# A change to a kernel

A Trainium2 kernel in raw Bass. Each change is traced through the code before it is run; then its result is given, and at the end why.

## The inputs

From the reference program:

~~~python
kernel_name = 'mk_decoder_postln_d4_seqx_r8_3918d8'
~~~

The reference program's inputs, by name, type and shape:

~~~text
x: float32 [8, 128, 256]
ctx_2048: float32 [8, 128, 256]
mask_BxS2_bk0: bool [8, 128]
L0_attn_w_qkv: float32 [3072, 256]
L0_attn_w_proj: float32 [256, 2048]
L0_xattn_Wq: float32 [512, 256]
L0_xattn_Wk: float32 [256, 64]
L0_xattn_Wv: float32 [256, 64]
L0_xattn_Wsk: float32 [256, 64]
L0_xattn_Wsv: float32 [256, 64]
L0_xattn_Wo: float32 [256, 256]
L0_ffn_weight: float32 [256, 256]
L0_ffn_lora_A: float32 [8, 16, 256]
L0_ffn_lora_B: float32 [8, 256, 16]
L0_ffn_router_w: float32 [8, 256]
L1_attn_Wq: float32 [256, 2048]
L1_attn_Wk: float32 [256, 2048]
L1_attn_Wv: float32 [256, 2048]
L1_attn_Wo: float32 [2048, 256]
L1_attn_lambda_init: float32 [16]
L1_xattn_gamma: float32 []
L1_ffn_gate_w: float32 [32, 256]
L1_ffn_Wg: float32 [32, 256, 96]
L1_ffn_Wu: float32 [32, 256, 96]
L1_ffn_Wd: float32 [32, 96, 256]
L1_ffn_cWg: float32 [16, 256, 128]
L1_ffn_cWu: float32 [16, 256, 128]
L1_ffn_cWd: float32 [16, 128, 256]
L2_attn_Wq: float32 [256, 256]
L2_attn_bq: float32 [256]
L2_attn_Wk: float32 [256, 256]
L2_attn_bk: float32 [256]
L2_attn_Wv: float32 [256, 256]
L2_attn_bv: float32 [256]
L2_attn_Wo: float32 [256, 256]
L2_attn_bo: float32 [256]
L2_xattn_w: float32 [256]
L2_xattn_u: float32 [256]
L2_ffn_Wg: float32 [16, 256]
L2_ffn_W1: float32 [16, 176, 256]
L2_ffn_W2: float32 [16, 256, 176]
L2_ffn_W3: float32 [16, 176, 256]
L2_ffn_W1s: float32 [352, 256]
L2_ffn_W2s: float32 [256, 352]
L2_ffn_W3s: float32 [352, 256]
L3_attn_in_proj_w: float32 [256, 1024]
L3_attn_conv_w: float32 [512, 1, 4]
L3_attn_conv_b: float32 [512]
L3_attn_x_proj_w: float32 [512, 160]
L3_attn_dt_proj_w: float32 [128, 512]
L3_attn_dt_proj_b: float32 [512]
L3_attn_out_proj_w: float32 [512, 256]
L3_attn_A_log: float32 [512, 16]
L3_attn_D_param: float32 [512]
L3_ffn_gate_w: float32 [8, 256]
L3_ffn_w1: float32 [8, 128, 256]
L3_ffn_w2: float32 [8, 256, 128]
L3_ffn_w3: float32 [8, 128, 256]
L3_ffn_sw1: float32 [128, 256]
L3_ffn_sw2: float32 [256, 128]
L3_ffn_sw3: float32 [128, 256]
~~~

## The kernel

This version passes the check below. Parts that the changes do not touch are left out, as marked.

~~~python
from collections import namedtuple
from contextlib import ExitStack
import numpy as np
import concourse.bass as bass
from concourse import mybir
F32 = mybir.dt.float32
F32R = mybir.dt.float32r
BF16 = mybir.dt.bfloat16
U16 = mybir.dt.uint16
U8 = mybir.dt.uint8
ALU = mybir.AluOpType
ACT = mybir.ActivationFunctionType
# ... lines 13 to 62 left out
        for src, k0, n, col in segs:
# ... lines 64 to 70 left out
    for part in range(3):
# ... lines 72 to 85 left out
VPIECES = ((1, 0, 32, 0, 0, 0), (0, 0, 32, 0, 32, 0), (1, 0, 64, 0, 64, 1), (0, 0, 64, 1, 0, 1), (1, 0, 64, 1, 64, 2),
# ... lines 87 to 93 left out
        self.sem, self.base = sem, base
    def at(self, n):
        return self.sem, (self.base + n if n > 0 else 0)
class Engine:
    def __init__(self, e, sem):
        self.e, self.sem, self.n, self.seen = e, sem, 0, {}
    def wait_ge(self, sem, value):
        if value > self.seen.get(sem, 0):
            self.seen[sem] = value
            self.e.wait_ge(sem, value)
# ... lines 104 to 112 left out
    def tt(self, o, a, b, op):
        return self.e.tensor_tensor(o, a, b, op)
# ... lines 115 to 118 left out
    def st3(self, o, a, s, b, op0, op1):
        return self.e.scalar_tensor_tensor(out=o, in0=a, scalar=s, in1=b, op0=op0, op1=op1)
# ... lines 121 to 124 left out
def build(nc, A, out):
    with ExitStack() as ctx:
        def sb(name, shape, dt=F32):
# ... lines 128 to 131 left out
        Y = sb("Y", [128, 8, 256])
        XT = sb("XT", [128, 2, 1024])
        CX = sb("CX", [128, 8, 256])
        CT = sb("CT", [128, 2, 1024])
# ... lines 136 to 147 left out
        with nc.sbuf_tensor("R1", [128, 12288], F32R) as R1:
# ... lines 149 to 152 left out
        banks = [ctx.enter_context(nc.psum_tensor(f"ps{i}", [128, 512], F32))[:, :] for i in range(8)]
        class Room:
            def __init__(self, *regions):
                self.left = [[t, 0, size] for t, size in regions]
            def take(self, n, dt=F32):
                w = n if dt != BF16 else (n + 1) // 2
                for r in self.left:
                    if r[1] + w <= r[2]:
                        a = r[0][:, r[1]:r[1] + w]
                        r[1] += w
                        return a.bitcast(dt) if dt == BF16 else a
                raise ValueError("no room")
            def ring(self, k, n):
                return [self.take(n) for _ in range(k)]
# ... lines 167 to 170 left out
        def stage(**counts):
            made = {}
            for name, n in counts.items():
                if name not in sems:
                    sems[name], sent[name] = sem("s_" + name), 0
                made[name] = Signal(sems[name], sent[name])
                sent[name] += n
            return namedtuple("Stage", made)(**made)
# ... lines 179 to 181 left out
        s_q = [sem(f"s_q{i}") for i in range(6)]
        s_k = [sem(f"s_k{i}") for i in range(3)]
        s_b = [sem(f"s_b{i}") for i in range(3)]
        s_sh, s_table = [sem(f"s_sh{i}") for i in range(3)], sem("s_table")
        sq = nc.dram_tensor("sq", (2, 2, 16, 8, 3, 512), F32).ap()
        shd = nc.dram_tensor("shd", (48, 1024), F32).ap()
        sk = nc.dram_tensor("sk", (2, 2, 8, 8, 3, 512), F32).ap()
        def smc(n):
            return sm[:, SM[n][0]:SM[n][1]]
        def cfc(n):
            return cf[:, CF[n][0]:CF[n][1]]
# ... lines 193 to 205 left out
        def four(i):
            return slice(512 * i, 512 * (i + 1))
# ... lines 208 to 220 left out
        N = {}
# ... lines 222 to 226 left out
        def need_xt(e, l, b):
            if l == 0:
                e.wait_ge(s_x, 16)
            else:
                e.wait_ge(*N[l - 1].xt.at(b + 1))
# ... lines 232 to 239 left out
        def dve_add(e, l, b, src, base=None, scalar=None):
# ... lines 241 to 289 left out
        def dve_soft(e, bank, E, m, n, w, done):
            s3 = bank[:, 0:n * w].rearrange("p (n w) -> p n w", n=n)
            e3 = E[:, 0:n * w].rearrange("p (n w) -> p n w", n=n)
            e.red(m[:, 0:n], s3, ALU.max).then_inc(e.sem, e.up())
            e.settle()
            e.tt(e3, s3, m[:, 0:n].unsqueeze(2).broadcast_to([128, n, w]), ALU.subtract).then_inc(done.sem, 1)
        def pe_turn(e, E, T, n=4):
# ... lines 297 to 299 left out
        class GroupedAttention:
            def __init__(self, l):
# ... lines 302 to 313 left out
                self.T = T = stage(xh=8, xs=8, wh=12, wl=12, worked=112, taken_a=24, taken_d=80, scored=32, softed=32,
                                   exped=32, rowed=32, scaled=32, turned=32, copied=32, valued=32, gathered=32)
# ... lines 316 to 370 left out
            def pe_job(self, e, job):
# ... lines 372 to 389 left out
                else:
                    x, g, h, n = job
                    _, o, part = self.parts(g)[0 if x == "q" else 1]
                    size = 512 if x == "q" else 256
                    e.wait_ge(*T.wl.at(part + 1))
# ... lines 395 to 400 left out
            def pe_scores(self, e, i):
# ... lines 402 to 417 left out
                t.then_inc(T.scored.sem, 1)
            def pe(self, e):
# ... lines 420 to 422 left out
                for i in range(36):
                    if 0 <= i - 4:
# ... lines 425 to 429 left out
                        e.wait_ge(*T.copied.at(j + 1))
                        O = banks[4 + (2 * j + 1) % 3]
# ... lines 432 to 434 left out
                        t.then_inc(T.valued.sem, 1)
                    if 0 <= i - 3 < 32:
# ... lines 437 to 439 left out
                        pe_turn(e, self.E[j % 4], banks[4 + 2 * j % 3]).then_inc(T.turned.sem, 1)
# ... lines 441 to 449 left out
            def dve_job(self, e, job):
# ... lines 451 to 462 left out
                elif not self.by_act(job):
                    x, g, h, n = job
                    e.wait_ge(*T.worked.at(self.place[job] + 1))
                    to = self.q[g % 2][:, 1024 * h:1024 * (h + 1)] if x == "q" else self.k[g // 2 % 2]
                    e.e.tensor_copy(to[:, four(n)], k).then_inc(T.taken_d.sem, 1)
            def dve(self, e):
# ... lines 469 to 472 left out
                for i in range(36):
                    if 0 <= i - 2 < 32:
                        j = i - 2
                        r = self.r[j % 3]
                        e.wait_ge(*T.exped.at(j + 1))
# ... lines 478 to 481 left out
                    if i < 32:
                        e.wait_ge(*T.scored.at(i + 1))
                        e.wait_ge(*T.turned.at(i - 3))
# ... lines 485 to 492 left out
            def act_split(self, e, g):
                T = self.T
                for src, o, part in self.parts(g):
# ... lines 496 to 498 left out
                    e.e.copy(self.half(self.WH, o, 2 * src.shape[2]), src).then_inc(T.wh.sem, 1)
            def act_job(self, e, job):
# ... lines 501 to 504 left out
                if job[0] == "v":
                    _, g, t0 = job
                    e.e.copy(self.v[g // 2 % 2][:, 128 * t0:128 * (t0 + 4)], k).then_inc(T.taken_a.sem, 1)
                else:
                    x, g, h, n = job
                    to = self.q[g % 2][:, 1024 * h:1024 * (h + 1)]
                    e.e.copy(to[:, four(n)], k).then_inc(T.taken_a.sem, 1)
            def act(self, e):
# ... lines 513 to 517 left out
                for i in range(36):
                    if 0 <= i - 4:
                        j = i - 4
                        g, b = divmod(j, 4)
                        e.wait_ge(*T.valued.at(j + 1))
                        if g >= 2:
                            e.wait_ge(*T.worked.at(self.place["o", g - 2, 7] + 1))
                        src = banks[4 + (2 * j + 1) % 3].rearrange("p (x h s c) -> p x h s c", x=2, h=2, s=8)
                        o3 = self.o[g % 2].rearrange("p (h n) -> p h n", h=2)
                        for h in range(2):
                            to = o3[:, h, :].rearrange("p (s m x c) -> p m x s c", s=8, m=4, x=2)[:, b]
# ... lines 529 to 531 left out
                    if 0 <= i - 3 < 32:
                        j = i - 3
                        e.wait_ge(*T.turned.at(j + 1))
                        e.wait_ge(*T.valued.at(j - 1))
                        e.e.copy(self.P[j % 2], banks[4 + 2 * j % 3]).then_inc(T.copied.sem, 1)
                    if i < 32:
                        E = self.E[i % 4]
                        e.wait_ge(*T.softed.at(i + 1))
                        e.act(E, E, ACT.Exp, scale=self.scale).then_inc(T.exped.sem, 1)
# ... lines 541 to 546 left out
            def pool(self, e):
                T = self.T
                def split(g):
                    for src, o, part in self.parts(g):
                        n = 2 * src.shape[2]
                        e.wait_ge(*T.wh.at(part + 1))
                        if g:
                            e.wait_ge(*T.worked.at(self.place[self.products(g - 1)[-1]] + 1))
                        e.tt(self.half(self.WL, o, n), src, self.half(self.WH, o, n), ALU.subtract).then_inc(T.wl.sem, 1)
                split(0)
                for i in range(34):
                    if 0 <= i - 2:
# ... lines 559 to 561 left out
                        e.tt(e3, e3, self.r[j % 3].unsqueeze(2).broadcast_to([128, 4, 128]),
                             ALU.mult).then_inc(T.scaled.sem, 1)
                    if i % 4 == 0 and i < 28:
                        split(i // 4 + 1)
                for b in range(8):
# ... lines 567 to 602 stand in the diff
                return self.VP[b % 2].rearrange("p (g c j e) -> p g c j e", g=8, c=4, j=4)
            def pe(self, e):
                T, l = self.T, self.l
                work = banks[0]
# ... lines 607 to 609 left out
                def queries(p, s, k):
                    n, t0, t1 = self.PARTS[p]
                    for c in range(4):
                        t = e.mm(k[:, 0:t1 - t0], self.wq[:, c, tok(s)],
                                 (CT if c < 2 else XT)[:, c % 2, 512 * n + t0:512 * n + t1], c == 0, c == 3)
                    t.then_inc(T.wproj.sem, 1)
                def keys(p, i, k):
                    n, t0, t1 = self.PARTS[p]
                    src = XT if i == 0 else CT
                    for c in range(2):
                        t = e.mm(k[0:64, 0:t1 - t0], self.wkv[:, 2 * i, c, :], src[:, c, 512 * n + t0:512 * n + t1], c == 0,
                                 c == 1)
                    t.then_inc(T.wproj.sem, 1)
                for p in range(2):
# ... lines 624 to 651 stand in the diff
                        for c in range(2):
                            t = e.mm(k[:, 64 * i:64 * (i + 1)], src[:, c, tok(b)], self.wkv[:, 2 * i + 1, c, :], c == 0, c == 1)
                    t.then_inc(T.vproj.sem, 1)
                def scores(v):
# ... lines 656 to 664 stand in the diff
                            m = e.mm(banks[2 + x][:, col:col + mems * n], self.Q4[r:r + 24, s, 4 * B + j, :],
                                     self.K4[r:r + 24, 0:mems, s, 128 * B + k0:128 * B + k0 + n], True, True)
                    m.then_inc(T.scored.sem, 1)
                def values(u):
# ... lines 669 to 676 stand in the diff
                            m = e.mm(O[64 * x:64 * x + 36, tok(t)], v4[:, 2 * t + x, c, :], self.P[(2 * u + x) % 4][:, tok(c)],
                                     c == 0, c == 3)
                    m.then_inc(T.valued.sem, 1)
                def upright(b, hf):
                    if hf:
                        e.wait_ge(*T.divided.at(2 * b + 1))
# ... lines 683 to 690 stand in the diff
                        t = e.e.transpose(work[:, 36 * x:36 * (x + 1)], self.OU[b % 2][r, tok(x)], ident[r, r])
                    t.then_inc(T.upright.sem, 1)
                vals(0)
                for v in range(41):
# ... lines 695 to 714 stand in the diff
                        upright(B - 2, 1)
                    if t4 == 1 and 2 <= B <= 9:
                        b = B - 2
                        e.wait_ge(*T.divided.at(2 * b + 2))
                        for j in range(4):
                            t = tp(e, work[0:64, tok(j)], self.OB[b % 2][:, 64 * j:64 * (j + 1)])
                        t.then_inc(T.oturned.sem, 1)
                    if t4 == 2 and 2 <= B <= 9:
                        b = B - 2
                        e.wait_ge(*T.ocopied.at(b + 1))
                        for h in range(4):
                            t = e.mm(work[:, 0:256], self.AO[0:64, tok(h)], self.wo[0:64, h, :], h == 0, h == 3)
                        t.then_inc(T.wout.sem, 1)
                    if t4 == 0 and 3 <= B <= 10:
                        b = B - 3
                        e.wait_ge(*T.vcopied.at(min(b + 4, 8)))
                        pe_turn_state(e, l, b)
            def dve(self, e):
                T, l = self.T, self.l
                for x in range(2):
# ... lines 735 to 775 stand in the diff
                    e.wait_ge(*T.upright.at(2 * b + hf + 1))
                    e.e.reciprocal(rc3, o4[:, :, :, 8]).then_inc(e.sem, e.up())
                    e.settle()
                    if hf == 0:
                        e.wait_ge(*T.oturned.at(b - 1))
                    ob = self.OB[b % 2].rearrange("p (j x h d) -> p j x h d", j=4, x=4, h=2)[:, :, :, hf, :]
                    for j in range(4):
                        t = e.tt(ob[:, j], o4[:, :, j, 0:8], rc3[:, :, j].unsqueeze(2).broadcast_to([128, 4, 8]), ALU.mult)
                    t.then_inc(T.divided.sem, 1)
                for i in range(81):
                    B, t8 = divmod(i, 8)
                    if t8 == 0 and 3 <= B <= 10:
                        dve_norm(e, l, B - 3)
                    if t8 == 0 and 2 <= B <= 9:
                        divide(B - 2, 0)
                    if t8 == 2 and 2 <= B <= 9:
                        divide(B - 2, 1)
                    if t8 == 6 and 2 <= B <= 9:
                        e.wait_ge(*T.wout.at(B - 1))
# ... lines 795 to 818 stand in the diff
                    e.wait_ge(s_al, 16)
                    e.st3(E, banks[2 + i % 2], float(1.0 / np.sqrt(np.float32(8))), alibi[:, t8, :], ALU.mult,
                          ALU.add).then_inc(T.biased.sem, 1)
                    e.wait_ge(*T.biased.at(i + 1))
                    e.wait_ge(*T.exped.at(i - 3))
                    e.red(m[:, 0:1], E[:, 0:64], ALU.max, negate=True)
# ... lines 825 to 901 stand in the diff
                        e.wait_ge(*T.vproj.at(1))
# ... lines 903 to 909 stand in the diff
                                t = e.act(E[:, c0:c0 + n], E[:, c0:c0 + n], ACT.Exp, bias=m[:, j:j + 1])
                            t.then_inc(T.exped.sem, 1)
                    if 0 <= v - 1 < 32:
                        for j in (2 * v - 2, 2 * v - 1):
# ... lines 914 to 929 stand in the diff
                    if t4 == 1 and 2 <= B <= 9:
                        b = B - 2
                        e.wait_ge(*T.oturned.at(b + 1))
                        e.wait_ge(*T.wout.at(b))
                        e.e.copy(self.AO.rearrange("p (h j q) -> p h j q", h=4, j=4)[0:64],
                                 banks[0][0:64, :].rearrange("p (j h q) -> p h j q", j=4, h=4)).then_inc(T.ocopied.sem, 1)
                    if t4 == 0 and 3 <= B <= 10:
                        act_copy_state(e, l, B - 3)
            def pool(self, e):
                T, l = self.T, self.l
                need_room(e, l)
# ... lines 941 to 976 stand in the diff
                room = Room((AR0, 11312), (AR2, 5120))
                rounded = Room((R2, 7168))
                self.q = room.ring(2, 2048)
                self.k = room.ring(2, 2048)
                self.v = room.ring(2, 2048)
                self.o = room.ring(2, 256)
                self.P = room.ring(2, 256)
                self.E = room.ring(5, 512)
                self.m = room.ring(3, 4)
                self.r = room.ring(3, 4)
                self.lam = room.take(16)
                self.T = T = stage(xh=8, xs=8, wh=24, wl=24, worked=160, taken_a=64, taken_d=88, scored=64, biased=64, maxed=64,
                                   exped=64, rowed=64, scaled=64, joined=64, turned=64, copied=64, valued=64, gathered=64, lam=1)
                self.X = Halves(l, T, rounded.take(2048), rounded.take(2048))
                self.WH, self.WL = rounded.take(1536), rounded.take(1536)
# ... lines 992 to 996 left out
                for job in order:
                    if job[0] == "o" and job[1] >= 56:
                        self.emptied[job] = N[l].added.at(job[1] - 56 + 1)
# ... lines 1000 to 1023 left out
            def part(self, z, i):
# ... lines 1025 to 1066 left out
            def pe_scores(self, e, i):
# ... lines 1068 to 1073 left out
                e.wait_ge(*T.biased.at(i - 1))
# ... lines 1075 to 1079 left out
                t.then_inc(T.scored.sem, 1)
            def pe(self, e):
# ... lines 1082 to 1084 left out
                for i in range(70):
                    if i >= 6:
                        self.pe_job(e, ("o", i - 6))
                    if 0 <= i - 5 < 64:
# ... lines 1089 to 1093 left out
                        e.wait_ge(*T.copied.at(j + 1))
                        e.wait_ge(*T.gathered.at(j))
                        O = banks[5]
# ... lines 1097 to 1099 left out
                        t.then_inc(T.valued.sem, 1)
                    if 0 <= i - 4 < 64:
                        j = i - 4
                        e.wait_ge(*T.joined.at(j + 1))
                        e.wait_ge(*T.copied.at(j))
                        pe_turn(e, self.E[j % 5], banks[4], 2).then_inc(T.turned.sem, 1)
# ... lines 1106 to 1109 left out
                    if i >= 63:
                        e.wait_ge(*T.biased.at(64))
                        pe_turn_state(e, self.l, i - 63)
                pe_turn_state(e, self.l, 7)
            def dve_job(self, e, job):
# ... lines 1115 to 1126 left out
                elif not self.by_act(job):
                    x, g, h, n = job
                    e.wait_ge(*T.worked.at(self.place[job] + 1))
                    to = (self.q if x == "q" else self.k)[g % 2][:, 1024 * h:1024 * (h + 1)]
                    e.e.tensor_copy(to[:, four(n)], k).then_inc(T.taken_d.sem, 1)
            def dve(self, e):
# ... lines 1133 to 1143 left out
                for i in range(70):
# ... lines 1145 to 1153 left out
                    if 0 <= i - 2 < 64:
# ... lines 1155 to 1157 left out
                        e.wait_ge(*T.exped.at(j + 1))
# ... lines 1159 to 1165 left out
                    if i < 64:
                        E, m = self.E[i % 5], self.m[i % 3]
                        e.wait_ge(*T.scored.at(i + 1))
                        e.wait_ge(*T.turned.at(i - 4))
                        e.wait_ge(*T.exped.at(i - 2))
# ... lines 1171 to 1173 left out
                        t.then_inc(T.biased.sem, 1)
                        e.wait_ge(*T.biased.at(i + 1))
                        e.red(m, E.rearrange("p (h w) -> p h w", h=4), ALU.max, negate=True).then_inc(T.maxed.sem, 1)
# ... lines 1177 to 1180 left out
            def act_split(self, e, g):
                T = self.T
                for i, src in enumerate(self.parts(g)):
# ... lines 1184 to 1186 left out
                    e.e.copy(self.part(self.WH, i), src).then_inc(T.wh.sem, 1)
            def act_job(self, e, job):
# ... lines 1189 to 1192 left out
                if job[0] == "v":
                    _, g, t0 = job
                    e.e.copy(self.v[g % 2][:, 256 * t0:256 * (t0 + 2)], k).then_inc(T.taken_a.sem, 1)
                else:
                    x, g, h, n = job
                    to = (self.q if x == "q" else self.k)[g % 2][:, 1024 * h:1024 * (h + 1)]
                    e.e.copy(to[:, four(n)], k).then_inc(T.taken_a.sem, 1)
            def act(self, e):
# ... lines 1201 to 1207 left out
                for i in range(70):
                    if 0 <= i - 5 < 64:
                        j = i - 5
                        e.wait_ge(*T.valued.at(j + 1))
                        e.wait_ge(*T.worked.at(self.place["o", j - 2] + 1 if j >= 2 else 0))
                        e.e.copy(self.o[j % 2], banks[5][:, 0:256]).then_inc(T.gathered.sem, 1)
                    if 0 <= i - 4 < 64:
                        j = i - 4
                        e.wait_ge(*T.turned.at(j + 1))
                        e.wait_ge(*T.valued.at(j - 1))
                        e.e.copy(self.P[j % 2], banks[4][:, 0:256]).then_inc(T.copied.sem, 1)
                    if i < 64:
                        E = self.E[i % 5]
                        e.wait_ge(*T.maxed.at(i + 1))
                        for x in range(4):
                            t = e.act(E[:, tok(x)], E[:, tok(x)], ACT.Exp, bias=self.m[i % 3][:, x:x + 1])
                        t.then_inc(T.exped.sem, 1)
# ... lines 1225 to 1231 left out
            def pool(self, e):
                T = self.T
                def split(g):
                    for i, src in enumerate(self.parts(g)):
# ... lines 1236 to 1238 left out
                        e.tt(self.part(self.WL, i), src, self.part(self.WH, i), ALU.subtract).then_inc(T.wl.sem, 1)
# ... lines 1240 to 1380 left out
        class ColumnAttention:
            def __init__(self, l):
# ... lines 1383 to 1391 left out
                self.T = stage(parity=1, zeroed=3, ones=2, vplaced=8, keyed=8, scored=32, maxed=64, exped=64, turned=32,
                               copied=64, valued=8, lifted=8, shared=8)
# ... lines 1394 to 1397 left out
            def pe_values(self, e, b, part):
                T, O, P = self.T, banks[6], self.pairs(b)
# ... lines 1400 to 1490 left out
            def pool(self, e):
# ... lines 1492 to 1495 left out
                for b in range(11):
# ... lines 1497 to 1509 left out
                    if b < 8:
                        e.wait_ge(*T.valued.at(b - 1))
                        for h in range(2):
                            to = self.values(b)[:, :, h, :].rearrange("p c (s h d) -> p c s h d", h=2, d=16)[:, :, :, h, :]
# ... lines 1514 to 1837 left out
        class RotaryAttention:
            def __init__(self, l, after):
# ... lines 1840 to 1850 left out
                self.T = stage(ones=1, made=24, taken=24, roped=8, keyed=16, scored=32, maxed=32, exped=32, turned=32,
                               copied=32, valued=32, divided=8, upright=8, lifted=8, biased=8, wout=8)
# ... lines 1853 to 2018 left out
            def pool(self, e):
# ... lines 2020 to 2028 left out
                def keys(m):
                    b, c = divmod(m, 2)
                    e.wait_ge(*T.roped.at(4 * (b // 4) + 4))
                    e.wait_ge(*T.scored.at(2 * m - 6))
                    e.tt(self.KB[m % 4].rearrange("p (h n) -> p h n", h=8),
                         self.k3[:, c, tok(b)].unsqueeze(1).broadcast_to([128, 8, 128]),
                         cfc("bm16").unsqueeze(2).broadcast_to([128, 8, 128]), ALU.mult).then_inc(T.keyed.sem, 1)
# ... lines 2036 to 2054 left out
        class WeightedKeyValues:
# ... lines 2056 to 2075 left out
            def dve_past(self, e, b):
                T, o = self.T, self.by_half(self.past)
                turned = self.by_half(state_bank(self.l - 1))
# ... lines 2079 to 2166 left out
        class Mamba:
# ... lines 2168 to 2352 left out
            def dve_squares(self, e, b):
                T, rm, sq = self.T, self.rm[b], self.sq[b]
# ... lines 2355 to 2731 left out
        at, place = 0, {}
# ... lines 2733 to 2801 left out
def kt(a):
# ... lines 2803 to 2893 left out
def kernel(**inputs):
# ... lines 2895 to 2897 left out
    arrays, A = {}, {}
    for name, a in pack(inputs).items():
        arrays[f"in_{name}"] = a
        A[name] = nc.dram_tensor(f"in_{name}", a.shape, mybir.dt.from_np(a.dtype), kind="ExternalInput").ap()
# ... lines 2902 to 2905 left out
~~~

## The check

Each version is built for the chip and then run in the instruction-level simulator with its race detector on. The run must end, and the outputs must be finite and agree with the reference within bounds. A version can fail by a data race, a semaphore race, a deadlock, NaN or inf, wrong values, a read of memory that it has not written, or a refusal by the build. The simulator fills memory that was never written with NaN and refuses most reads of bytes that still belong to an earlier tile.

## Change 1, to the kernel above

~~~diff
--- before.py
+++ after.py
@@ -567,36 +567,41 @@
                     pool_rstd(e, self.l, b)
         class WindowAttention:
             PARTS = ((0, 0, 128), (0, 128, 512), (1, 0, 512))
+            PIECES = (slice(0, 4), slice(4, 8), slice(8, 11))
             def __init__(self, l):
                 self.l = l
                 self.k0 = first_chunk[l]
                 room = Room((AR0, 11312))
                 rounded = Room((R1, 12288))
                 self.qt = room.ring(2, 1024)
-                self.kt = room.ring(2, 1024)
-                self.A, self.B = room.take(2048), room.take(2048)
-                self.Y = Y[:, :, :].rearrange("p b n -> p (b n)")
+                Z, self.KK = room.take(2048), room.take(2048)
+                self.ql = [Z[:, 0:1024], room.take(1024)]
+                self.kt = [room.take(1024), self.KK[:, 0:1024]]
+                self.kl = [Z[:, 1024:2048], self.KK[:, 1024:2048]]
                 Qg, Kg = rounded.take(8 * 1024), rounded.take(4 * 1024)
                 self.VP = room.ring(2, 8 * 4 * 36)
                 self.m = room.ring(4, 4)
                 self.RC = room.ring(2, 32)
                 self.AO = room.take(512)
-                self.qt3 = [b.rearrange("p (c n) -> p c n", c=2) for b in self.qt]
-                self.kt3 = [b.rearrange("p (c n) -> p c n", c=2) for b in self.kt]
+                self.q2 = [[b.bitcast(F32R).rearrange("p (c n) -> p c n", c=2) for b in z] for z in (self.qt, self.ql)]
+                self.k2 = [[b.bitcast(F32R).rearrange("p (c n) -> p c n", c=2) for b in z] for z in (self.kt, self.kl)]
                 self.Q4 = Qg.rearrange("p (s k n) -> p s k n", s=2, n=128)
                 self.K4 = Kg.rearrange("p (i s n) -> p i s n", i=2, s=2)
                 W0 = W[:, self.k0 % 3, :]
                 W1 = W[:, (self.k0 + 1) % 3, :]
                 self.E = [W0[:, 2560 + 512 * i:3072 + 512 * i] for i in range(3)] + [W1[:, 3088:3600]]
-                self.P = [W1[:, 1040 + 512 * i:1552 + 512 * i] for i in range(4)]
-                self.VT = [self.qt[0][:, 128 * i:128 * (i + 1)] for i in range(2)]
+                self.P = [W1[:, 1040 + 512 * i:1552 + 512 * i] for i in (3, 2, 1, 0)]
+                Y2 = Y[:, :, :].rearrange("p b n -> p (b n)")
+                self.stages = {(0, 0): Y2[:, 1536:2048], (0, 1): self.P[3], (1, 0): Y2[:, 0:1536], (1, 1): self.KK[:, 0:1536],
+                               (2, 0): Z, (2, 1): Z}
+                self.VT = [W1[:, 3600 + 128 * i:3728 + 128 * i] for i in range(2)]
                 self.OB = [self.qt[0][:, 256 * i:256 * (i + 1)] for i in (1, 2)]
-                self.OU = [self.kt[1][:, four(i)] for i in range(2)]
+                self.OU = [self.kt[0][:, four(i)] for i in range(2)]
                 self.wq = W0[:, 0:1024].rearrange("p (c n) -> p c n", c=4)
                 self.wkv = W0[:, 1024:1536].rearrange("p (i c n) -> p i c n", i=4, c=2)
                 self.wo = W0[:, 1536:2560].rearrange("p (h n) -> p h n", h=4)
-                self.T = stage(zeroed=2, wproj=12, qcopied=6, kcopied=6, phi=9, plo=9, vproj=8, vcopied=8,
-                               vplaced=8, scored=32, biased=64, maxed=64, exped=64, turned=64, copied=64, valued=32,
+                self.T = stage(zeroed=2, wproj=12, high=12, low=12, qfirst=1, qplaced=5, kfirst=1, kplaced=2, vproj=8, vcopied=8,
+                               vplaced=24, scored=32, biased=64, maxed=64, exped=64, turned=64, copied=64, valued=32,
                                lifted=8, upright=16, divided=16, oturned=8, ocopied=8, wout=8)
                 released[self.k0] = self.T.wout.at(8)
             def vp(self, b):
@@ -624,28 +629,25 @@
                     for b in range(1) if p == 0 else range(1, 4):
                         need_xt(e, l, b)
                     for s in range(2):
-                        queries(p, s, banks[4 * p + s])
+                        queries(p, s, self.product_bank(p, s))
                     for i in range(2):
                         if p == i == 1:
                             need_xt(e, l, 7)
-                        keys(p, i, banks[4 * p + 2 + i])
-                def last_part(x):
-                    if x == 0:
+                        keys(p, i, self.product_bank(p, 2 + i))
+                def last_third(x):
+                    if x == 1:
                         e.wait_ge(*T.vcopied.at(1))
-                        for b in range(4, 8):
-                            need_xt(e, l, b)
-                    e.wait_ge(*T.qcopied.at(4 + min(x, 2)))
-                    e.wait_ge(*T.kcopied.at(4 + max(x - 2, 0)))
+                    e.wait_ge(*T.low.at(7 + x))
                     if x < 2:
-                        queries(2, x, work)
+                        queries(2, x, self.product_bank(2, x))
                     else:
-                        keys(2, x - 2, work)
+                        keys(2, x - 2, self.product_bank(2, x))
                 def vals(b):
                     k = work[:, 0:128] if b == 0 else banks[7][:, 256:384]
                     if b == 0:
-                        e.wait_ge(*T.qcopied.at(1))
+                        e.wait_ge(*T.low.at(1))
                     else:
-                        e.wait_ge(*T.kcopied.at(4))
+                        e.wait_ge(*T.low.at(8))
                         e.wait_ge(*T.vcopied.at(b))
                         e.wait_ge(*N[l].xt.at(b - 3))
                     for i, src in ((0, XT), (1, CT)):
@@ -656,9 +658,10 @@
                     B, t = divmod(v, 4)
                     s = t // 2
                     e.wait_ge(*T.biased.at(2 * v))
-                    e.wait_ge(*T.kcopied.at(4))
-                    e.wait_ge(*T.qcopied.at(4))
-                    e.wait_ge(*T.plo.at(3 if B == 0 else 6 if B < 4 else 9))
+                    e.wait_ge(*T.low.at(4))
+                    third = 0 if B == 0 else 1 if B < 4 else 2
+                    e.wait_ge(*(T.kplaced.at(third) if third else T.kfirst.at(1)))
+                    e.wait_ge(*(T.qplaced.at(2 * third + s) if third + s else T.qfirst.at(1)))
                     for j, mems, k0, n, col in SCORES:
                         for x in range(2):
                             r = 64 * (t % 2) + 32 * x
@@ -669,8 +672,9 @@
                     b, t = divmod(u, 4)
                     O = banks[(5, 1)[b % 2]]
                     e.wait_ge(*T.copied.at(2 * u + 2))
-                    e.wait_ge(*T.vplaced.at(b + 1))
+                    e.wait_ge(*T.vplaced.at(3 * b + 3))
                     e.wait_ge(*T.lifted.at(b - 1))
+                    e.wait_ge(*T.low.at(6 if b == 0 else 11))
                     v4 = self.VP[b % 2].rearrange("p (g c e) -> p g c e", g=8, c=4)
                     for c in range(4):
                         for x in range(2):
@@ -683,8 +687,7 @@
                     elif b:
                         e.wait_ge(*N[l].added.at(b))
                     else:
-                        e.wait_ge(*T.qcopied.at(6))
-                        e.wait_ge(*T.kcopied.at(6))
+                        e.wait_ge(*T.low.at(12))
                     e.wait_ge(*T.lifted.at(b + 1))
                     r = slice(64 * hf, 64 * hf + 36)
                     for x in range(4):
@@ -695,20 +698,19 @@
                     B, t4 = divmod(v, 4)
                     if v < 32:
                         scores(v)
-                    if v < 2:
-                        last_part(2 * v)
+                    if 2 <= v < 6:
+                        last_third(v - 2)
                     if t4 == 2 and B < 7:
                         vals(B + 1)
                     if 0 <= v - 3 < 32:
                         values(v - 3)
                     if 0 <= v - 1 < 32:
                         e.wait_ge(*T.copied.at(2 * v - 2))
+                        e.wait_ge(*T.low.at(7))
                         for x in range(2):
                             j = 2 * v - 2 + x
                             e.wait_ge(*T.exped.at(j + 1))
                             pe_turn(e, self.E[j % 4], banks[(4, 6)[x]]).then_inc(T.turned.sem, 1)
-                    if v < 2:
-                        last_part(2 * v + 1)
                     if t4 == 3 and 1 <= B <= 8:
                         upright(B - 1, 0)
                     if t4 == 0 and 2 <= B <= 9:
@@ -735,41 +737,21 @@
                     e.wait_ge(*T.zeroed.at(x + 1))
                     for _, _, n, c, p0, j in VPIECES:
                         e.e.memset(self.vp(x)[p0:p0 + n, :, c, j, 8:9], 1.0).then_inc(e.sem, e.up())
-                def copy_keys(p, i):
-                    n, t0, t1 = self.PARTS[p]
-                    k = banks[4 * p + 2 + i] if p < 2 else banks[0]
-                    e.wait_ge(*T.wproj.at(4 * p + 3 + i))
-                    e.e.tensor_copy(self.kt3[n][0:64, 1 - i, t0:t1], k[0:64, 0:t1 - t0]).then_inc(T.kcopied.sem, 1)
-                def parts_k(p):
-                    n, t0, t1 = self.PARTS[p]
-                    s4 = self.A.rearrange("p (i s n) -> p i s n", i=2, s=2)[:, :, :, t0:t1]
-                    to = self.K4[:, :, :, 512 * n + t0:512 * n + t1]
-                    e.wait_ge(*T.phi.at(3 * p + 1))
-                    for i in range(2):
-                        t = e.st3(to[:, i], to[:, i], cfc("lowk"), s4[:, i], ALU.mult, ALU.add)
-                    t.then_inc(T.plo.sem, 1)
-                def parts_q(p, s, sg):
-                    n, t0, t1 = self.PARTS[p]
-                    src = sg.rearrange("p (h k q) -> p h k q", h=4, q=32)[:, :, t0 // 32:t1 // 32]
-                    to = self.Q4[:, s, 16 * n + t0 // 32:16 * n + t1 // 32, :].rearrange("p k (h q) -> p h k q", h=4)
-                    e.wait_ge(*T.phi.at(3 * p + s + 2))
-                    for h in range(4):
-                        t = e.st3(to[:, h], to[:, h], cfc("lowq"), src[:, h], ALU.mult, ALU.add)
-                    t.then_inc(T.plo.sem, 1)
+                def low(p, x):
+                    to, src, high = self.product(p, x, 1), self.product_bank(p, x), self.product(p, x, 0)
+                    e.wait_ge(*T.high.at(4 * p + x + 1))
+                    e.tt(to, src[0:to.shape[0], 0:to.shape[1]], high, ALU.subtract).then_inc(T.low.sem, 1)
                 for p in range(2):
-                    for i in range(2):
-                        copy_keys(p, i)
-                def place_values(b):
+                    for x in range(4):
+                        low(p, x)
+                def place_values(b, pieces):
                     e.settle()
                     e.wait_ge(*T.vcopied.at(b + 1))
                     e.wait_ge(*T.valued.at(4 * (b - 1)))
-                    for src, r0, n, c, p0, j in VPIECES:
+                    for src, r0, n, c, p0, j in VPIECES[pieces]:
                         t = e.e.tensor_copy(self.vp(b)[p0:p0 + n, :, c, j, 0:8],
                                             self.VT[b % 2][r0:r0 + n, 64 * src:64 * src + 64].rearrange("p (g d) -> p g d", g=8))
                     t.then_inc(T.vplaced.sem, 1)
-                parts_k(0)
-                parts_q(0, 0, self.B)
-                parts_q(0, 1, self.Y)
                 def divide(b, hf):
                     o4 = banks[0][:, 0:144].rearrange("p (x j e) -> p x j e", x=4, j=4)
                     rc3 = self.RC[hf][:, 0:16].rearrange("p (x j) -> p x j", x=4)
@@ -795,24 +777,8 @@
                         dve_add(e, l, B - 2, banks[0][:, 0:256])
                     if i >= 64:
                         continue
-                    if i == 1:
-                        place_values(0)
-                    if t8 == 7 and B < 7:
-                        place_values(B + 1)
-                    if i == 2:
-                        copy_keys(2, 0)
-                        parts_k(1)
-                    if i == 3:
-                        copy_keys(2, 1)
-                        parts_q(1, 0, self.B)
-                    if i == 4:
-                        parts_q(1, 1, self.Y)
-                    if i == 12:
-                        parts_k(2)
-                    if i == 14:
-                        parts_q(2, 0, self.B)
-                    if i == 22:
-                        parts_q(2, 1, self.A)
+                    if i in (7, 9, 11, 13):
+                        low(2, (i - 7) // 2)
                     E, m = self.E[i % 4], self.m[i % 4]
                     e.wait_ge(*T.scored.at(i // 2 + 1))
                     e.wait_ge(*T.turned.at(i - 3))
@@ -825,77 +791,72 @@
                     e.red(m[:, 1:2], E[:, 64:192], ALU.max, negate=True)
                     e.red(m[:, 2:4], E[:, 192:512].rearrange("p (j w) -> p j w", j=2), ALU.max,
                           negate=True).then_inc(T.maxed.sem, 1)
-            def act_queries(self, e, p, s):
-                T = self.T
+                    if i == 1:
+                        for x in range(3):
+                            place_values(0, self.PIECES[x])
+                    if t8 in (1, 3, 7) and i > 4 and (i + 1) // 8 < 8:
+                        place_values((i + 4) // 8, self.PIECES[(7, 1, 3).index(t8)])
+            @staticmethod
+            def product_bank(p, x):
+                return banks[4 * p + x] if p < 2 else banks[1 - x % 2]
+            def product(self, p, x, part):
                 n, t0, t1 = self.PARTS[p]
-                e.wait_ge(*T.wproj.at(4 * p + s + 1))
-                k = banks[4 * p + s] if p < 2 else banks[0]
-                e.e.copy(self.qt3[n][:, s, t0:t1], k[:, 0:t1 - t0]).then_inc(T.qcopied.sem, 1)
-            def act_parts_k(self, e, p):
+                if x < 2:
+                    return self.q2[part][n][:, x, t0:t1]
+                return self.k2[part][n][0:64, 3 - x, t0:t1]
+            def act_high(self, e, p, x):
+                to = self.product(p, x, 0)
+                e.wait_ge(*self.T.wproj.at(4 * p + x + 1))
+                e.e.copy(to, self.product_bank(p, x)[0:to.shape[0], 0:to.shape[1]]).then_inc(self.T.high.sem, 1)
+            def send_q(self, e, p):
                 n, t0, t1 = self.PARTS[p]
-                e.wait_ge(s_k[p], 128)
-                for i in range(2):
-                    t = e.e.copy(self.K4[:, i, :, 512 * n + t0:512 * n + t1],
-                                 self.A.rearrange("p (i s n) -> p i s n", i=2, s=2)[:, i, :, t0:t1])
-                t.then_inc(self.T.phi.sem, 1)
-            def act_parts_q(self, e, p, s, sg):
+                to = sq[n].rearrange("s g d v n -> (g d) s v n")[:, :, :, t0:t1]
+                e.wait_ge(*self.T.high.at(4 * p + 2))
+                for s in range(2):
+                    src = self.q2[0][n][:, s, t0:t1].bitcast(F32).unsqueeze(1).broadcast_to([128, 2, t1 - t0])
+                    e.e.dma_start(to[:, s, 0:2], src).then_inc(s_b[p], 16)
+                e.wait_ge(*self.T.low.at(4 * p + 2))
+                e.e.dma_start(to[:, :, 2], self.q2[1][n][:, :, t0:t1].bitcast(F32)).then_inc(s_b[p], 16)
+            def send_k(self, e, p):
                 n, t0, t1 = self.PARTS[p]
-                e.wait_ge(s_q[2 * p + s], 64)
-                e.e.copy(self.Q4[:, s, 16 * n + t0 // 32:16 * n + t1 // 32, :].rearrange("p k (h q) -> p h k q", h=4),
-                         sg.rearrange("p (h k q) -> p h k q", h=4, q=32)[:, :, t0 // 32:t1 // 32]).then_inc(self.T.phi.sem, 1)
-            def send_q(self, e, p, s):
+                to = sk[n].rearrange("i g d v n -> (g d) i v n")[:, :, :, t0:t1]
+                e.wait_ge(*self.T.high.at(4 * p + 4))
+                for v in (0, 2):
+                    e.e.dma_start(to[:, :, v], self.k2[0][n][0:64, :, t0:t1].bitcast(F32)).then_inc(s_b[p], 16)
+                e.wait_ge(*self.T.low.at(4 * p + 4))
+                e.e.dma_start(to[:, :, 1], self.k2[1][n][0:64, :, t0:t1].bitcast(F32)).then_inc(s_b[p], 16)
+            def bring_q(self, e, p, s):
                 n, t0, t1 = self.PARTS[p]
-                e.wait_ge(*self.T.qcopied.at(2 * p + s + 1))
-                e.e.dma_start(sq[n, s].rearrange("g d v n -> (g d) v n")[:, :, t0:t1],
-                              self.qt3[n][:, s, t0:t1].unsqueeze(1).broadcast_to([128, 3, t1 - t0])).then_inc(s_b[p], 16)
-            def send_k(self, e, p, i):
-                n, t0, t1 = self.PARTS[p]
-                e.wait_ge(*self.T.kcopied.at(2 * p + 2))
-                e.e.dma_start(sk[n, i].rearrange("g d v n -> (g d) v n")[:, :, t0:t1],
-                              self.kt3[n][0:64, i, t0:t1].unsqueeze(1).broadcast_to([64, 3, t1 - t0])).then_inc(s_b[p], 16)
-            def bring_q(self, e, p, s, sg):
-                n, t0, t1 = self.PARTS[p]
-                s3 = sg.rearrange("p (h n) -> p h n", h=4)[:, :, t0:t1]
+                to = self.stages[p, s].rearrange("p (h n) -> p h n", h=4)
                 for r in range(4):
                     src = sq[n, s].rearrange("(r h) d v n -> r (d v) h n", r=4)[r][:, :, t0:t1]
-                    e.e.dma_start(s3[32 * r:32 * r + 24], src).then_inc(s_q[2 * p + s], 16)
+                    e.e.dma_start(to[32 * r:32 * r + 24], src).then_inc(s_q[2 * p + s], 16)
+            def place_q(self, p, s):
+                n, t0, t1 = self.PARTS[p]
+                to = self.Q4[:, s, 16 * n + t0 // 32:16 * n + t1 // 32, :]
+                return to.rearrange("p k (h q) -> p h k q", h=4), self.stages[p, s].rearrange("p (h k q) -> p h k q", h=4, q=32)
+            def round_k(self, p):
+                n, t0, t1 = self.PARTS[p]
+                to = self.K4[:, :, :, 512 * n + t0:512 * n + t1].rearrange("p i s n -> p (i s) n")
+                return to, to.bitcast(F32)
             def bring_k(self, e, p):
                 n, t0, t1 = self.PARTS[p]
-                s4 = self.A.rearrange("p (i s n) -> p i s n", i=2, s=2)[:, :, :, t0:t1]
                 for r in range(4):
-                    for i in range(2):
-                        src = sk[n, i].rearrange("(s r) d v n -> r (d v) s n", s=2)[r][:, :, t0:t1]
-                        e.e.dma_start(s4[32 * r:32 * r + 24, i], src).then_inc(s_k[p], 16)
-            def act_late(self, e, i):
-                if i < 2:
-                    self.act_queries(e, 2, i)
-                if i == 2:
-                    self.act_parts_k(e, 1)
-                if i == 3:
-                    self.act_parts_q(e, 1, 0, self.B)
-                if i == 4:
-                    self.act_parts_q(e, 1, 1, self.Y)
-                if i == 12:
-                    self.act_parts_k(e, 2)
-                if i == 14:
-                    self.act_parts_q(e, 2, 0, self.B)
-                if i == 22:
-                    self.act_parts_q(e, 2, 1, self.A)
+                    src = sk[n].rearrange("i (s r) d v n -> r (d v) i s n", s=2)[r][:, :, :, t0:t1]
+                    e.e.dma_start(self.K4[32 * r:32 * r + 24, :, :, 512 * n + t0:512 * n + t1].bitcast(F32), src).then_inc(s_k[p], 16)
             def act(self, e):
                 T, l = self.T, self.l
                 need_room(e, l)
-                self.act_queries(e, 0, 0)
-                self.act_queries(e, 0, 1)
-                self.send_q(e, 0, 1)
-                e.wait_ge(s_b[0], 64)
-                e.wait_ge(*N[l - 1].normed.at(8))
-                self.bring_q(e, 0, 1, self.Y)
-                self.act_queries(e, 1, 0)
-                self.act_queries(e, 1, 1)
-                self.act_parts_k(e, 0)
-                self.act_parts_q(e, 0, 0, self.B)
-                self.act_parts_q(e, 0, 1, self.Y)
-                e.wait_ge(s_b[1], 64)
+                for x in range(4):
+                    self.act_high(e, 0, x)
+                e.wait_ge(s_b[0], 96)
+                self.bring_q(e, 0, 1)
+                for x in range(4):
+                    self.act_high(e, 1, x)
+                e.wait_ge(s_k[0], 64)
+                e.e.copy(*self.round_k(0)).then_inc(T.kfirst.sem, 1)
+                e.wait_ge(s_q[0], 64)
+                e.e.copy(*self.place_q(0, 0)).then_inc(T.qfirst.sem, 1)
                 for v in range(41):
                     B, t4 = divmod(v, 4)
                     if v == 0:
@@ -903,7 +864,6 @@
                         e.e.copy(self.VT[0], banks[0][:, 0:128]).then_inc(T.vcopied.sem, 1)
                     for i in (2 * v, 2 * v + 1):
                         if i < 64:
-                            self.act_late(e, i)
                             E, m = self.E[i % 4], self.m[i % 4]
                             e.wait_ge(*T.maxed.at(i + 1))
                             for j, (c0, n) in enumerate(SEG):
@@ -914,16 +874,20 @@
                             e.wait_ge(*T.turned.at(j + 1))
                             e.wait_ge(*T.valued.at(j // 2 - 1))
                             e.e.copy(self.P[j % 4], banks[(4, 6)[j % 2]]).then_inc(T.copied.sem, 1)
+                    if 2 <= v < 6:
+                        if v == 4:
+                            e.wait_ge(*T.qplaced.at(3))
+                        self.act_high(e, 2, v - 2)
                     if t4 == 2 and B < 7:
                         b = B + 1
                         e.wait_ge(*T.vproj.at(b + 1))
-                        e.wait_ge(*T.vplaced.at(b - 1))
+                        e.wait_ge(*T.vplaced.at(3 * (b - 1)))
                         e.e.copy(self.VT[b % 2], banks[7][:, 256:384]).then_inc(T.vcopied.sem, 1)
                     if t4 == 2 and 1 <= B <= 8:
                         b = B - 1
                         e.wait_ge(*T.valued.at(4 * b + 4))
                         e.wait_ge(*T.upright.at(2 * b - 2))
-                        e.wait_ge(s_b[2], 64)
+                        e.wait_ge(s_b[1], 96)
                         for r in (slice(0, 36), slice(64, 100)):
                             t = e.e.copy(self.OU[b % 2][r, :], banks[(5, 1)[b % 2]][r, :])
                         t.then_inc(T.lifted.sem, 1)
@@ -941,36 +905,31 @@
                 e.wait_ge(*N[l - 1].normed.at(8))
                 for x in self.VP:
                     e.e.memset(x, 0.0).then_inc(T.zeroed.sem, 1)
+                for p, s in ((0, 1), (1, 0), (1, 1), (2, 0), (2, 1)):
+                    if p and s == 0:
+                        e.wait_ge(s_k[p], 64)
+                        e.e.tensor_copy(*self.round_k(p)).then_inc(T.kplaced.sem, 1)
+                    e.wait_ge(s_q[2 * p + s], 64)
+                    e.e.tensor_copy(*self.place_q(p, s)).then_inc(T.qplaced.sem, 1)
                 for b in range(8):
                     pool_rstd(e, l, b)
             def sp(self, e):
-                T = self.T
                 need_room(e, self.l)
-                self.send_q(e, 0, 0)
-                self.send_k(e, 0, 0)
-                self.send_k(e, 0, 1)
-                e.wait_ge(s_b[0], 64)
+                self.send_q(e, 0)
+                self.send_k(e, 0)
+                e.wait_ge(s_b[0], 96)
                 self.bring_k(e, 0)
-                self.bring_q(e, 0, 0, self.B)
-                for s in range(2):
-                    self.send_q(e, 1, s)
-                for i in range(2):
-                    self.send_k(e, 1, i)
-                e.wait_ge(s_b[1], 64)
                 e.wait_ge(*N[self.l - 1].normed.at(8))
-                self.bring_k(e, 1)
-                self.bring_q(e, 1, 0, self.B)
-                self.bring_q(e, 1, 1, self.Y)
-                for s in range(2):
-                    self.send_q(e, 2, s)
-                for i in range(2):
-                    self.send_k(e, 2, i)
-                e.wait_ge(s_b[2], 64)
-                e.wait_ge(*T.plo.at(5))
-                self.bring_k(e, 2)
-                self.bring_q(e, 2, 0, self.B)
-                e.wait_ge(*T.plo.at(7))
-                self.bring_q(e, 2, 1, self.A)
+                self.bring_q(e, 0, 0)
+                for p in (1, 2):
+                    self.send_q(e, p)
+                    self.send_k(e, p)
+                    e.wait_ge(s_b[p], 96)
+                    self.bring_k(e, p)
+                    self.bring_q(e, p, 0)
+                    if p == 2:
+                        e.wait_ge(*self.T.qplaced.at(4))
+                    self.bring_q(e, p, 1)
         class DifferenceAttention:
             def __init__(self, l):
                 self.l = l
~~~

### Trace

1. Hunks in order.
- `__init__`: AR0 is re-cut (Z, KK, `ql`, `kt`, `kl`). `q2`/`k2` are F32R views, `P` is reversed, `stages` is new, VT moves to W1[3600:3856], OU moves to kt[0], and the signals are recounted.
- PE: `last_third` runs at v=2..5 on banks 1/0, with waits on `low`, `qplaced`, `kplaced`, `qfirst`, `kfirst` and `vplaced` in threes.
- DVE: `low` replaces the key copies and the `parts_*` functions. `place_values` is cut into pieces.
- ACT/SP/Pool: new `act_high`, `send_*`, `bring_*`, `place_q`, in-place `round_k`. `s_b` waits become 96 and `s_k` waits 64.

2. Space. 2048 (qt) + 4096 (Z, KK) + 1024 (ql[1]) + 1024 (kt[0]) + 2304 (VP) + 16 + 64 + 512 = 11088 of 11312, as before. VP still starts at 8192. The unchanged W0 slices reach column 4096, so W1[3600:3856] is inside W. How much of the chunk k0+1 is loaded is left out.

3. Types. Is a DMA into F32R a cast, which HWDGE cannot do? The sends and `bring_k` bitcast to F32. `bring_q` into P[3] does not, but P multiplies the AR0-backed F32 VP, and `wq` multiplies the F32 XT, so W is consistent with F32. Y, Z and KK are F32. `round_k` writes F32R from the F32 view of exactly the same elements, and `place_q` writes F32R.

4. Shapes. `to[:, s, 0:2]` is [128,2,w], as is its broadcast source. `bring_k` has i and s dims: DRAM s step 4·8·3·512=49152, i step 98304, so they merge; in K4 the steps are 1024 and 2048, also mergeable. Stage widths 512, 1536, 2048 equal 4·w for w=128, 384, 512. Nothing mismatches.

5. Arithmetic. Queries are stored as high, high, low; keys as v=0 high, v=1 low, v=2 high. The product is qh·kh + qh·kl + ql·kh. Key index 3-x equals the old 1-i. The split is the usual three terms.

6. DMA counts. `send_q` gives 3 DMAs and `send_k` 3: 6·16=96. `bring_k` gives 4·16=64 and each `bring_q` 64 on its own `s_q`. The Trainium skill says only the full count means landed; each wait takes the full count. The names `s_b`, `s_k` and `s_q` appear in no other printed class.

7. Projection banks. p0 uses banks 0-3, p1 banks 4-7. `product_bank(2,x)` is 1,0,1,0.
- `last_third(0)` waits low 7, past low 2 for bank 1.
- x=1 also waits `vcopied.at(1)` for bank 0.
- x=2 waits low 9, x=3 low 10, which are the previous readers of those banks.
- Values use bank 5 after low 6 and bank 1 after low 11. Turns wait low 7 for banks 4/6, `vals(b)` low 8 for bank 7, the first upright low 12 for bank 0.
Every `low` follows its ACT `high` by semaphore, so PE, ACT and DVE do not meet in a bank.

8. Removed waits. The `need_xt` calls for blocks 4..7 are gone from the last third. The surviving `if p == i == 1: need_xt(e, l, 7)` already waits for `xt.at(8)` before the loop. That closes it.

9. Does the v=2..5 interleave deadlock? ACT issues high(2,0) at v=2 after maxed 6 and turned 4; DVE needs it at i=7, PE wrote the product at v=2 before the turns. high(2,1) follows maxed 8; DVE needs it at i=9. high(2,2) at v=4 follows maxed 10 and `qplaced.at(3)`; DVE needs it at i=11. high(2,3) follows maxed 12, needed at i=13. PE v=4 waits biased 8, already behind low 9; v=5 waits biased 10, behind low 10. qplaced 3 depends on part 1's sends, which need only low 8. No circle.

10. Value pieces. b=0 is placed at i=1. b=1: i=7, 9, 11 give (i+4)//8=1 and pieces 0, 1, 2. b=7: i=55, 57, 59. i=63 is excluded by `(i + 1) // 8 < 8`. Total 24. The full VPIECES list is left out, but the 512 columns, with the five printed pieces filling up to column 256, leave room for six more pieces of 32 or 64 rows, consistent with the slice end 11. Values for b=1 at v=7 need vplaced 6, reached at i=11. VT reuse: at v=6, b=2 waits vplaced 3; at v=26, b=7 waits 18. VP reuse still waits `valued.at(4 * (b - 1))`.

11. Staging overlaps, one at a time.
- P[3] holds stage (0,1). ACT overwrites it for j=3 at v=2 after turned 4; PE issued scores(2), which waited qplaced 1, before that turn. Ordered.
- KK[0:1536] holds stage (1,1). Keys of part 2 write KK only after `qplaced.at(3)`.
- Z holds ql[0]/kl[0]. SP brings (2,0) after s_b[1] reached 96, so the reads have landed; (2,1) waits `qplaced.at(4)`.
- Y2[0:1536] is read by Pool before qplaced 2. `dve_add` first runs at i=22, after scored 11, behind qplaced 3.
- OU and OB sit in kt[0] and qt[0]; `lifted` waits s_b[1]≥96 on ACT, and divides follow lifted through upright.

12. Scores. v=0 waits kfirst and qfirst; v=2 qplaced 1; v=4 kplaced 1 and qplaced 2; v=6 qplaced 3; v=16 kplaced 2, qplaced 4; v=18 qplaced 5. Pool's order (0,1),(1,0),(1,1),(2,0),(2,1) gives those numbers. Pool reaches `pool_rstd` after qplaced 5, whose inputs need low 12 at i=13, well before the norm at i=24.

13. Earlier writes. P[3] and K4's first part are now filled after `need_room` but without a wait of the issuing engine on `N[l-1].normed.at(8)` in front of them. Could the previous layer still read W1[1040:1552] or R1? The body of `need_room` and much of the previous layer are left out. For Y, SP does keep the `normed.at(8)` wait. Parts of AR0[0:8192] were already written early.

14. Gap rows. DMAs fill rows 32r..32r+23, while `round_k` and `place_q` read all 128 partitions. Rows 24-31 of K4 in R1 and of P[3] are now read where the old copies read rows of A, B and Y. Did an earlier layer write them? Those lines are left out; the matmuls take only `r:r+24`, so the values do not reach a result. This remains an open risk of an unwritten read, not a shown one.

15. Weighing. Counts, banks, stage reuse and waits all close on printed lines. The riskiest new access whose order is printed is key high(2,2) into KK over stage (1,1), closed by `e.wait_ge(*T.qplaced.at(3))`. The residual risks are the gap rows and the early W1/R1 writes, neither demonstrated. The forecast is a pass.

Verdict before the run: it passes the check (chance of passing: 66 in 100).

### Result

The version read memory that it had not written, or went out of bounds.

~~~text
RuntimeError: Attempt to read data for sbuf tensor R1 (id: 22) accessed memory that's potentially conflicting with
  - AR2 (line 151, 
~~~

## Trying a fix

Step 14 found it: `round_k` reads K4, thus R1, on all 128 partitions, while `bring_k` fills 24 of every 32. The gap bytes likely still belong to AR2, as the cut message says. `place_q` has the same slip; both must copy only filled rows.

~~~diff
--- before.py
+++ after.py
@@ -836,4 +836,8 @@
                 to = self.Q4[:, s, 16 * n + t0 // 32:16 * n + t1 // 32, :]
                 return to.rearrange("p k (h q) -> p h k q", h=4), self.stages[p, s].rearrange("p (h k q) -> p h k q", h=4, q=32)
+            def copy_rows(self, copy, to, src, sem):
+                for r in range(4):
+                    t = copy(to[32 * r:32 * r + 24], src[32 * r:32 * r + 24])
+                t.then_inc(sem, 1)
             def round_k(self, p):
                 n, t0, t1 = self.PARTS[p]
@@ -855,7 +859,7 @@
                     self.act_high(e, 1, x)
                 e.wait_ge(s_k[0], 64)
-                e.e.copy(*self.round_k(0)).then_inc(T.kfirst.sem, 1)
+                self.copy_rows(e.e.copy, *self.round_k(0), T.kfirst.sem)
                 e.wait_ge(s_q[0], 64)
-                e.e.copy(*self.place_q(0, 0)).then_inc(T.qfirst.sem, 1)
+                self.copy_rows(e.e.copy, *self.place_q(0, 0), T.qfirst.sem)
                 for v in range(41):
                     B, t4 = divmod(v, 4)
@@ -909,7 +913,7 @@
                     if p and s == 0:
                         e.wait_ge(s_k[p], 64)
-                        e.e.tensor_copy(*self.round_k(p)).then_inc(T.kplaced.sem, 1)
+                        self.copy_rows(e.e.tensor_copy, *self.round_k(p), T.kplaced.sem)
                     e.wait_ge(s_q[2 * p + s], 64)
-                    e.e.tensor_copy(*self.place_q(p, s)).then_inc(T.qplaced.sem, 1)
+                    self.copy_rows(e.e.tensor_copy, *self.place_q(p, s), T.qplaced.sem)
                 for b in range(8):
                     pool_rstd(e, l, b)
~~~

Each copy now reads exactly the rows that the DMAs filled, and score matmuls read only `r:r+24`. The last of four copies increments once, so every count and space total stays. The new risk is on Pool, where a start at partition 32 or higher puts other Q7 cores on rows than a full copy did, against earlier or later layers. The early writes to W1 and R1 may still hide a race. A pass is more likely than not. Chance of passing: 66 in 100.

The patched version failed with a data race.

~~~text
RaceCondition: Serialization hazard (Pool instruction with Q7 core 0 reading SBUF partitions 32-47 then Pool instruction with Q7 core 2 reading SBUF partitions 32-47): the earlier instruction is Pool instruction #94 and engine Pool is only synchronized with Pool instructions through #92 when the current instruction issues; two Q7 cores both reading, or both writing, the same 16 SBUF partitions at the same time can corrupt data and hang the Pool engine (seen on trn2 hardware). Make the Pool engine wait for the earlier instruction's completion before it issues the current one.
Earlier instruction:
I-22474 :  PL TensorCopy out=[dt.float32r@R1_set+399360:[[12288, 24], [32, 4], [128, 16], [1, 32]]] in=[dt.float32@AR0_set+364032:[[11312, 24], [1, 2048]]] 
Current instruction:
[cut]
~~~

### A second try, on top of the first

The unwritten read is gone; the first patch fell short on Pool. The earlier instruction, #94, copies 24 rows from partition 32: its AR0 step is 11312, its R1 step 12288, and 399360 = 32 * 12288 + 4096 + 2048 is Q4's s=1, n=1. That is the last group, `place_q(2, 1)`. Counted from the operand's start, core 0 reads 32-47. The current instruction is cut, but core 2 on 32-47 fits a read starting at partition 0, likely in `pool_rstd`, next in program order. Pool is synchronized only through #92, so nothing holds that read behind #94. The row groups all use the same cores on the same rows. Pool must wait for the last group's increment, `qplaced` 5, before it leaves them. Waiting there once covers every later full-width instruction.

~~~diff
--- before.py
+++ after.py
@@ -916,4 +916,5 @@
                     e.wait_ge(s_q[2 * p + s], 64)
                     self.copy_rows(e.e.tensor_copy, *self.place_q(p, s), T.qplaced.sem)
+                e.wait_ge(*T.qplaced.at(5))
                 for b in range(8):
                     pool_rstd(e, l, b)
~~~

The fifth increment comes from the fourth copy of the last group, which follows #94 on the same cores, so the wait covers the whole group. Pool waits for its own earlier work, which adds no cycle and changes no count. The opposite turn, from the full `VP` memsets to the row copies, is closed through `zeroed`, DVE's `low` and the DMAs. What remains is a race or value fault later in the run, such as the early W1 writes. A pass is likely. Chance of passing: 81 in 100.

The patched version passed the check.

The run confirms the narrowed `round_k` reads and the wait on `qplaced.at(5)` together, though not on a chip. The patch cures both faults and adds only the order that the second one needs. It splits each copy into four and gives up the overlap of Pool's next work with the last group. Try 1's "both must copy only filled rows" is not proven for `place_q`: no run faulted its reads or tested its hunks alone. Try 2's reader in `pool_rstd` rests on left-out lines.

## Why change 1 failed

The check's own rule decides: most reads of bytes that still belong to an earlier tile are refused, this copy's among them, whether or not a result uses them. Before the change `act_parts_k` wrote K4 on all partitions from `self.A` in AR0, and the `st3` in `parts_k` read K4's gap rows only after that copy had written them. The printed matmuls do not take those rows, so their values reach no result (not run on a chip).

The second fault came from the first patch. Pool counts its Q7 cores from the operand's start partition, and two cores both reading, or both writing, the same 16 partitions need a completion wait or an explicit drain between them. As the change wrote them, Pool's copies all started at partition 0.

The trace in hindsight. Step 14 reached the place: "Rows 24-31 of K4 in R1 and of P[3] are now read". It left the risk open because the matmuls take `r:r+24`. That argument concerns values; the check refuses the read itself. The printed code shows 24 of each 32 rows written, all 128 read, and R1 opened by its own `with nc.sbuf_tensor("R1"...`, while another class takes its room from AR2. That was enough to rank the read above a pass. Step 15 instead called key high(2,2) into KK the riskiest access and set the gap rows aside as not demonstrated.

Bundling K4 with P[3] hid a difference: K4 is read in place in R1, while the q stages lie in W, Y and AR0, and no run reported a fault in those. Step 3 checked only that the F32 view covers the same elements, not who had written them.

Step 13's early writes to K4 and P[3] stay in the patched version, which passed.

To carry over. When a staging buffer is replaced by an in-place pass over the destination, compare the partitions that the DMA writes with those that the copy reads, under that tensor's name. Most reads of rows that no later matmul uses still fail the check if their bytes belong to an earlier tile. When a Pool copy is then cut by partitions, check which Q7 cores the Pool instructions before and after it put on the same rows, and where the cores differ and both read, or both write, those rows, put a wait of Pool for the earlier one's completion or an explicit drain between them.
